# A change to a kernel

A Trainium2 kernel in raw Bass for eight cores. Each change is traced through the code before it is run; then its result is given, and at the end why.

## The inputs

From the reference program:

~~~python
kernel_name = 'mk_seq_postln_d4_jaxref_r8_7d17a3'
~~~

The reference program's inputs, by name, type and shape, before any split over the cores:

~~~text
L0_attn_x: float32 [16, 256, 128]
L0_attn_Wq: float32 [128, 128]
L0_attn_bq: float32 [128]
L0_attn_Wdown: float32 [128, 32]
L0_attn_bdown: float32 [32]
L0_attn_Wup: float32 [32, 256]
L0_attn_bup: float32 [256]
L0_attn_Wout: float32 [128, 128]
L0_attn_bout: float32 [128]
L0_ffn_wg1: float32 [128, 32]
L0_ffn_bg1: float32 [32]
L0_ffn_wg2: float32 [32, 8]
L0_ffn_w_in: float32 [8, 128, 256]
L0_ffn_w_out: float32 [8, 256, 128]
L1_attn_w_down_q: float32 [64, 128]
L1_attn_w_down_kv: float32 [64, 128]
L1_attn_w_up_q: float32 [1024, 64]
L1_attn_w_up_k: float32 [1024, 64]
L1_attn_w_up_v: float32 [1024, 64]
L1_attn_w_out: float32 [128, 1024]
L1_attn_ln_scale: float32 [128]
L1_attn_ln_bias: float32 [128]
L1_ffn_g_shared: float32 [128]
L1_ffn_W1_s: float32 [2, 128, 512]
L1_ffn_b1_s: float32 [2, 512]
L1_ffn_W2_s: float32 [2, 512, 128]
L1_ffn_b2_s: float32 [2, 128]
L1_ffn_g_routed: float32 [128]
L1_ffn_W1_r: float32 [8, 128, 512]
L1_ffn_b1_r: float32 [8, 512]
L1_ffn_W2_r: float32 [8, 512, 128]
L1_ffn_b2_r: float32 [8, 128]
L1_ffn_centroids: float32 [128, 8]
L2_attn_in_proj_w: float32 [512, 128]
L2_attn_conv_w: float32 [256, 4]
L2_attn_conv_b: float32 [256]
L2_attn_x_proj_w: float32 [40, 256]
L2_attn_dt_proj_w: float32 [256, 8]
L2_attn_dt_proj_b: float32 [256]
L2_attn_A_log: float32 [256, 16]
L2_attn_D: float32 [256]
L2_attn_out_proj_w: float32 [128, 256]
L2_ffn_shared_w1: float32 [512, 128]
L2_ffn_shared_w2: float32 [128, 512]
L2_ffn_experts_w1: float32 [8, 512, 128]
L2_ffn_experts_w2: float32 [8, 128, 512]
L2_ffn_gate_w: float32 [8, 128]
L3_attn_Wq: float32 [128, 128]
L3_attn_bq: float32 [128]
L3_attn_Wk: float32 [128, 128]
L3_attn_bk: float32 [128]
L3_attn_Wv: float32 [128, 128]
L3_attn_bv: float32 [128]
L3_attn_Wo: float32 [128, 128]
L3_attn_bo: float32 [128]
L3_ffn_w_gate: float32 [352, 128]
L3_ffn_w_up: float32 [352, 128]
L3_ffn_w_down: float32 [128, 352]
~~~

## The kernel

This version passes the check below. Parts that the changes do not touch are left out, as marked.

~~~python
from collections import namedtuple
from contextlib import ExitStack
import concourse.bass as bass
from concourse import mybir
F32, F32R, BF16 = mybir.dt.float32, mybir.dt.float32r, mybir.dt.bfloat16
ALU = mybir.AluOpType
ACT = mybir.ActivationFunctionType
AX = mybir.AxisListType
P = 128
NCORES = 8
SEQS, T, D = 16, 256, 128
S = SEQS // NCORES
NTOK = S * T
# ... lines 14 to 27 left out
        self.eng, self.sem, self.k = eng, sem, 0
# ... lines 29 to 36 left out
class Tail:
# ... lines 38 to 41 left out
        def sem(name):
            return prog.semaphore(f"{room.tag}_{name}{s}")
# ... lines 44 to 67 left out
    def act(self, act):
        act.wait_ge(self.xt_ps, 1)
        act.activation(self.prog.XH[:, self.cols], self.turn_ps, ACT.Copy).then_inc(self.xh_kept, 1)
# ... lines 71 to 75 left out
class Program:
# ... lines 77 to 163 left out
    def load_x(self, first):
        nc, I = self.nc, self.ins
# ... lines 166 to 177 left out
        def scalar(act):
            act.wait_ge(xt_loaded, 16)
            act.activation(self.XH[:], xt_in, ACT.Copy).then_inc(x_high, 1)
# ... lines 181 to 186 left out
    def head_attention(self, sb):
        nc, I, ps = self.nc, self.ins, self.ps
        H, DH, DL = 16, 8, 32
        SCALE = 1.0 / float(DH) ** 0.5
        def sem(name):
            return self.semaphore("a0_" + name)
# ... lines 193 to 209 left out
        def setup_scalar(act):
            act.wait_ge(w_loaded, 32)
            act.activation(wh[:], w_in[:], ACT.Copy)
            act.activation(uh[:], up_in[:], ACT.Copy).then_inc(split, 1)
# ... lines 214 to 218 left out
        def main(load):
# ... lines 220 to 225 left out
            bA, bB, bC, bD = ([ps[4 * s + n] for s in range(S)] for n in range(4))
# ... lines 227 to 232 left out
            by_pool = sem("pool_products_ready")
# ... lines 234 to 251 left out
            def gpsimd(pool, ahead):
# ... lines 253 to 260 left out
                qk_products(pool, s, t).then_inc(by_pool, 1)
# ... lines 262 to 268 left out
            def scalar(act, ahead):
                load.scalar(act)
                act.wait_ge(loaded, LOADED)
                for s in range(S):
                    act.wait_ge(lat_ps[s], 1)
                    act.activation(lat_h[s][:], bB[s][0:DL, 0:T], ACT.Identity, bias=vec[0:DL, 2:3]).then_inc(lat_half[s], 1)
                for s in range(S):
                    act.wait_ge(v_ps[s], 1)
                    act.activation(qkv[s][:, 2, :], bB[s][:, T:2 * T], ACT.Identity, bias=vec[:, 5:6]).then_inc(v_done[s], 1)
                for s in range(S):
                    for t in range(KC):
                        act.wait_ge(tok_ps[s], t + 1)
                        act.activation(tok[s][:, t, 0:2, :, :].rearrange("p k h d -> p (k h d)"),
                                       (bA, bC)[t][s][:, 0:2 * D], ACT.Copy).then_inc(tok_kept[s], 1)
                for s in range(S):
                    for t in range(KC):
                        act.wait_ge(vtok_ps[s], t + 1)
                        act.activation(tok[s][:, t, 2, :, :].rearrange("p h d -> p (h d)"),
                                       (bA, bC)[t][s][:, 2 * D:3 * D], ACT.Copy).then_inc(vtok_kept[s], 1)
# ... lines 288 to 292 left out
                for s in range(S):
                    act.wait_ge(ont_ps[s], 1)
                    act.activation(ot[s][:], bB[s][:, 0:T], ACT.Copy).then_inc(ont_kept[s], 1)
                for s in range(S):
                    tail[s].act(act)
            def tensor(pe, ahead):
# ... lines 299 to 302 left out
                for s in range(S):
                    xh, xl = self.XH[:, s * T:(s + 1) * T], self.XL[:, s * T:(s + 1) * T]
                    mm3(nc, bB[s][0:DL, 0:T], wh[:, 2 * D:NW], wl[:, 2 * D:NW], xh, xl).then_inc(lat_ps[s], 1)
# ... lines 306 to 309 left out
                for s in range(S):
                    pe.wait_ge(lat_split[s], 1)
                    for r, o_ in enumerate((bC[s][:, 0:T], bC[s][:, T:2 * T], bB[s][:, T:2 * T])):
# ... lines 313 to 330 left out
                for s in range(S):
                    pe.wait_ge(on_done[s], KC)
                    for t in range(KC):
                        m = nc.tensor.transpose(bB[s][:, t * P:(t + 1) * P],
# ... lines 335 to 344 left out
            def vector(dve, ahead):
# ... lines 346 to 350 left out
                for s in range(S):
                    dve.wait_ge(lat_half[s], 1)
                    v.scalar_tensor_tensor(lat_l[s][:], bB[s][0:DL, 0:T], vec[0:DL, 2:3], lat_h[s][:].bitcast(F32),
# ... lines 354 to 363 left out
                for s in range(S):
                    for t in range(KC):
                        hgd = prod[s][:, t, :].rearrange("p (h g d) -> p h g d", h=H, g=H)
                        if (s, t) == POOL_TILE:
                            dve.wait_ge(by_pool, 1)
# ... lines 369 to 396 left out
    def mixture(self, sb, router, act_fn, n_shared, ht, rms=False, biases=False, turned=True,
                high_by="scalar"):
        nc, I, ps, tag = self.nc, self.ins, self.ps, sb.tag
# ... lines 400 to 403 left out
        NB = NTOK
# ... lines 405 to 414 left out
        def sem(name):
            return self.semaphore(f"{tag}_{name}")
# ... lines 417 to 442 left out
        def setup_scalar(act):
            for e in range(EARLY):
                act.wait_ge(first_loaded[e], 16)
                act.activation(w_h[:, e, :], w_in[:, e, :], ACT.Copy).then_inc(first_high, 1)
            act.wait_ge(wr_loaded, 16 * len(loads))
            if biases:
                act.activation(b2h[:], b2[:], ACT.Copy)
            act.activation(wrh[:], wr_in[:], ACT.Copy).then_inc(wr_high, 1)
# ... lines 451 to 472 left out
        def main():
            V, ta, te, tb_, s1, s2 = (sb(n, [P, NTILE, NR]) for n in ("V", "ta", "te", "tb", "s1", "s2"))
            m1, m2 = sb("m1", [P, NTILE]), sb("m2", [P, NTILE])
            gst = sb("gst", [2 * GK, NB], F32R)
            hh, hl = sb("hh", [P, HR, NB], F32R), sb("hl", [P, HR, NB], F32R)
            gsb, tmp, acc = sb("gsb", [P, 2, NB]), sb("tmp", [P, 2, NB]), sb("acc", [P, NB])
            if router == "mlp":
                hid_r = sb("hid_r", [32, NB])
            if rms:
                st, mv, ve, rs, xn = (sb("st", [P, NTILE, 6]), sb("mv", [P, NTILE, 2]), sb("ve", [P, NTILE]),
                                      sb("rs", [P, NTILE]), sb("xn", [P, NTILE, D]))
                RH, RL = sb("RH", [P, 2, NB], F32R), sb("RL", [P, 2, NB], F32R)
# ... lines 485 to 506 left out
            def scalar_rounded(k):
                return sum(rounded_by_scalar(n) for n in range(k + 1))
            def pieces(k):
                return slice(k // 3, k // 3 + 1) if k and k % 3 == 0 else slice(0)
            def x_parts(e):
                if rms:
                    g = 0 if e < n_shared else 1
                    return RH[:, g, :], RL[:, g, :]
# ... lines 515 to 544 left out
            def scalar(act, ahead):
                def split(e):
# ... lines 547 to 550 left out
                    act.activation(w_h[:, e % WR, :], w_in[:, e % RAW, :], ACT.Copy).then_inc(w_high, 1)
# ... lines 552 to 559 left out
                if rms:
                    act.wait_ge(rnt_ps, 1)
                    for g in range(2):
                        act.activation(RH[:, g, :], ps[bG][:], ACT.Copy, scale=gains[:, g:g + 1]).then_inc(rh_done, 1)
                for k in range(NU):
# ... lines 565 to 570 left out
                    if rounded_by_scalar(k):
# ... lines 572 to 574 left out
                        act.activation(hh[:, k % HR, :], hidden, ACT.Copy).then_inc(h_high_act, 1)
                    if k == GT:
                        act.wait_ge(gt_ps, 1)
                        act.activation(gst[:], ps[bR][0:2 * GK, :], ACT.Copy).then_inc(gt_high, 1)
                    for r in range(NR):
                        if gate_at(r) == k:
# ... lines 581 to 583 left out
                            act.activation(gsb[:, r % 2, :], ps[bG][:], ACT.Copy).then_inc(gbc_kept, 1)
# ... lines 585 to 587 left out
                    if n_shared and k == n_shared * ht + LAG - 1:
# ... lines 589 to 592 left out
                        act.activation(acc[:], ps[bO[0]][:], ACT.Copy).then_inc(acc_done, 1)
# ... lines 594 to 689 left out
            def vector(dve, ahead):
# ... lines 691 to 756 left out
                def rms_low(g):
                    dve.wait_ge(rh_done, 2)
                    v.scalar_tensor_tensor(RL[:, g, :], ps[bG][:], gains[:, g:g + 1], RH[:, g, :].bitcast(F32),
# ... lines 760 to 814 left out
    def latent_attention(self, sb):
        nc, I, ps = self.nc, self.ins, self.ps
# ... lines 817 to 832 left out
        def sem(name):
            return self.semaphore("a1_" + name)
# ... lines 835 to 848 left out
        def setup_scalar(act):
            for n in range(NUP):
                act.wait_ge(up_loaded[n], 16)
                act.activation(UH[:, n, :], up_in[:, n, :], ACT.Copy).then_inc(up_high, 1)
            act.wait_ge(loaded, 80)
            act.activation(wdh[:], wd_in[:], ACT.Copy).then_inc(wd_high, 1)
# ... lines 855 to 867 left out
        def main():
# ... lines 869 to 945 left out
            def scalar(act, ahead):
                for j in range(0, RQK, HPB // HPC):
                    act.activation(KH[:, j:j + HPB // HPC, :, :].rearrange("p j u t -> p (j u) t"), sel[:], ACT.Copy)
                for i in range(S):
                    act.wait_ge(hf_done, i + 1)
                    act.activation(hh[:, i * T:(i + 1) * T], hf[:, i * T:(i + 1) * T], ACT.Copy).then_inc(hh_done, 1)
                for i in range(S):
                    act.wait_ge(c_ps, i + 1)
                    act.activation(C[:, :, i * T:(i + 1) * T], ps[bLAT[i]][:].rearrange("p (r t) -> p r t", r=2),
                                   ACT.Copy).then_inc(ch_done, 1)
# ... lines 956 to 960 left out
                def high(g, r):
# ... lines 962 to 965 left out
                    for u, rows in enumerate(HEAD_ROWS):
                        h = act.activation((QH, KH)[r][rows, g % RQK, u, :], qk[rows, m % RT, :], ACT.Copy)
                    h.then_inc(hi_done, 1)
                    if r:
                        if g >= RKC:
                            act.wait_ge(klow_done, g - RKC + 1)
                        act.activation(kc[:, g % RKC, :], qk[:, m % RT, :], ACT.Copy).then_inc(kc_done, 1)
                def turned(w):
# ... lines 974 to 978 left out
                    act.activation(ot[:, j:j + 2, :], ps[bOT[i]][:].rearrange("p (j t) -> p j t", j=2),
                                   ACT.Copy).then_inc(ot_kept, 1)
                act.wait_ge(zeroed, 2)
                for c in range(STEPS):
# ... lines 983 to 991 left out
                    if batch_at(c) is not None:
# ... lines 993 to 997 left out
                        for u, rows in enumerate(MAX_ROWS):
                            m = act.activation(QL[rows, j:j + 2, u, :], ps[bM][0:MR, 0:T].unsqueeze(1).broadcast_to([MR, 2, T]),
                                               ACT.Copy)
                        m.then_inc(nm_kept, 1)
                    for i, k, half in values_at(c):
# ... lines 1003 to 1006 left out
                        act.activation(va[:, k, half * 8:(half + 1) * 8, 0:DH], ps[bank][:].rearrange("p (h d) -> p h d", d=DH),
                                       ACT.Copy).then_inc(v_kept, 1)
# ... lines 1009 to 1168 left out
                dve.wait_ge(rs_done, 1)
                for t in range(NTILE):
                    m = v.tensor_scalar(xn[:, t * P:(t + 1) * P], self.X[:, t, :], mv[:, t, 0:1], rs[:, t:t + 1], ALU.subtract, ALU.mult)
                m.then_inc(xn_done, 1)
                dve.wait_ge(xnt_ps, 1)
                for i in range(S):
                    cols = slice(i * T, (i + 1) * T)
                    v.tensor_scalar(hf[:, cols], ps[bPRE][:, cols], ln[:, 0:1], ln[:, 1:2], ALU.mult, ALU.add).then_inc(hf_done, 1)
                for i in range(S):
                    cols = slice(i * T, (i + 1) * T)
                    dve.wait_ge(hh_done, i + 1)
                    v.tensor_tensor(hl[:, cols], hf[:, cols], hh[:, cols].bitcast(F32), ALU.subtract).then_inc(hl_done, 1)
                for i in range(S):
                    cols = slice(i * T, (i + 1) * T)
                    dve.wait_ge(ch_done, i + 1)
                    for r, rows in enumerate(LO_ROWS):
                        m = v.tensor_tensor(C[rows, r, cols], ps[bLAT[i]][rows, r * T:(r + 1) * T],
                                            C[rows, r, cols].bitcast(F32), ALU.subtract)
                    m.then_inc(cl_done, 1)
                def product(g, r):
                    m = 2 * g + r
                    dve.wait_ge(qk_ps, m + 1)
                    if m >= RT:
                        dve.wait_ge(add_done, m - RT + 1)
                    v.tensor_tensor(rt[:, m % RT, :], ps[bQK[r]][:], cs[:], ALU.mult).then_inc(rt_done, 1)
                def q_low(g):
                    dve.wait_ge(hi_done, 2 * g + 1)
                    if g == 0:
                        dve.wait_ge(zeroed, 2)
                    for u, rows in enumerate(HEAD_ROWS):
                        m = v.tensor_tensor(QL[rows, g % RQK, u, :], qk[rows, 2 * g % RT, :],
                                            QH[rows, g % RQK, u, :].bitcast(F32), ALU.subtract)
                    m.then_inc(qlow_done, 1)
                def maximum(g, u):
                    n = 2 * g + u
                    dve.wait_ge(s_ps, n + 1)
                    v.tensor_reduce(negm[:, n // HPB, :, n % HPB:n % HPB + 1], ps[bM][:].rearrange("p (t k) -> p t k", t=KC),
                                    AX.X, ALU.max, negate=True).then_inc(max_done, 1)
                def normalise(g):
                    i, j = divmod(g, NJ)
                    dve.wait_ge(pv_done, 2 * g + 2)
                    heads = ps[bPV[g % 2]][:, 0:KC * HPC * DV].rearrange("p (t u e) -> p t u e", t=KC, u=HPC)
                    if g:
                        dve.wait_ge(on_done, g)
                    v.reciprocal(rec[:], heads[:, :, :, DH]).then_inc(rec_done, 1)
                    dve.wait_ge(rec_done, g + 1)
                    if i:
                        dve.wait_ge(ot_ps, j // 2 + 1)
                    v.tensor_tensor(o[:, :, HPC * j:HPC * (j + 1), :], heads[:, :, :, 0:DH],
                                    rec[:].unsqueeze(3).broadcast_to([P, KC, HPC, DH]), ALU.mult).then_inc(on_done, 1)
                for c in range(STEPS):
                    x = c - MAX_LAG
                    if c < NG and not projected_early(c):
                        for r in range(2):
                            product(c, r)
                    if 0 <= x < NG:
                        maximum(x, 0)
                    if 1 <= c <= NG:
                        q_low(c - 1)
                    if 0 <= x < NG:
                        maximum(x, 1)
                    for n, y in enumerate(weighed_at(c)):
                        normalise(y)
                        if projected_early(c + 1):
                            product(c + 1, n)
                    if c == STATS0:
                        tail[0].dve_stats(dve, link)
                    if c == NORM0:
                        tail[0].dve_norm(dve)
                    if c == LOW0:
                        tail[0].dve_low(dve)
                    if c == NG + 1:
                        ahead(dve)
                tail[1].dve_stats(dve, link)
                tail[1].dve_norm(dve)
                tail[1].dve_low(dve)
            return Engines(sync, gpsimd, scalar, tensor, vector)
        return setup, main
    def selective_scan(self, sb):
        nc, I, ps = self.nc, self.ins, self.ps
# ... lines 1249 to 1255 stand in the diff
        w_in, wh, wl = sb("w_in", [P, 4 * P]), sb("wh", [P, 4 * P], F32R), sb("wl", [P, 4 * P], F32R)
        xp_w, dt_w, out_w = sb("xp_w", [P, NCH, P]), sb("dt_w", [P, NCH * P]), sb("out_w", [P, NCH, D])
        sel = sb("sel", [64, 2 * NST * P], F32R)
        cw, cvec, a_log, am = sb("cw", [P, NCH, KCONV]), sb("cvec", [P, NCH, 3]), sb("a_log", [P, NCH, NST]), sb("a", [P, NCH, NST])
        w_loaded, loaded, sel_loaded, w_high = (sem("weights_loaded"), sem("constants_loaded"), sem("selectors_loaded"),
                                                sem("weights_high"))
        loads = ((xp_w, "m2_xp"), (dt_w, "m2_dt"), (out_w, "m2_out"), (cw, "m2_cw"), (cvec, "m2_cvec"), (a_log, "m2_alog"))
        def setup_sync(sp):
            sp.dma_start(w_in[:], I["m2_w"]).then_inc(w_loaded, 16)
            for dst, src in loads:
                sp.dma_start(dst[:], I[src]).then_inc(loaded, 16)
        def setup_scalar(act):
            act.wait_ge(w_loaded, 16)
            act.activation(wh[:], w_in[:], ACT.Copy).then_inc(w_high, 1)
        def setup_gpsimd(pool):
            pool.dma_start(sel[:], I["m2_sel"]).then_inc(sel_loaded, 16)
            pool.wait_ge(w_high, 1)
            pool.tensor_tensor(wl[:], w_in[:], wh[:].bitcast(F32), ALU.subtract)
            pool.wait_ge(loaded, 16 * len(loads))
            pool.wait_ge(sel_loaded, 16)
        setup = Engines(setup_sync, setup_gpsimd, setup_scalar, idle, idle)
        def main():
            sz, xt, delta, dx, cv = (sb(n, [P, NCH, NB]) for n in ("sz", "xt", "delta", "dx", "cv"))
# ... lines 1279 to 1288 stand in the diff
            dbl_ps, dt_kept, bc_kept, bc_low, dp_ps = (sem("bcdt_ready"), sem("dt_kept"), sem("bc_high"), sem("bc_low"),
                                                       sem("dt_ready"))
            ab_done, en_done, rl_done, lw_done, dx_done = (sem("abs_done"), sem("exp_done"), sem("relu_done"), sem("ln_done"),
                                                           sem("delta_ready"))
# ... lines 1293 to 1298 stand in the diff
                ahead(sp)
# ... lines 1300 to 1306 stand in the diff
                        pool.wait_ge(sum_done, q - RC + 1)
                    pool.tensor_tensor(hc[:, q % RC, :], h[:, q % RH, :], cs[:, n % 2, :], ALU.mult).then_inc(hc_done, 1)
                for s in range(S):
                    tail[s].pool(pool)
            def scalar(act, ahead):
                for k in range(NCH):
                    act.wait_ge(xz_ps, NCH + k + 1)
                    act.activation(sz[:, k, :], ps[bZ[k]][:], ACT.Silu).then_inc(sz_done, 1)
                for k in range(NCH):
                    act.wait_ge(conv_done, k + 1)
                    act.activation(xt[:, k, :], cv[:, k, :], ACT.Silu, bias=cvec[:, k, 0:1]).then_inc(xt_done, 1)
                act.wait_ge(dbl_ps, 1)
                act.activation(dbl[DT, :], ps[bDBL][DT, :], ACT.Copy).then_inc(dt_kept, 1)
                act.activation(bc[0:32, :], ps[bDBL][0:32, :], ACT.Copy)
                act.activation(bc_hi[32:64, :], ps[bDBL][32:64, :], ACT.Copy).then_inc(bc_kept, 1)
                act.activation(am[:, 0, :], a_log[:, 0, :], ACT.Exp)
                ahead(act)
                for k in range(NCH):
                    act.wait_ge(dp_ps, k + 1)
                    act.activation(ab[:, k, :], ps[bDP[k]][:], ACT.Abs, bias=cvec[:, k, 1:2]).then_inc(ab_done, 1)
                for k in range(NCH):
                    act.wait_ge(ab_done, k + 1)
                    act.activation(en[:, k, :], ab[:, k, :], ACT.Exp, scale=-1.0).then_inc(en_done, 1)
                for k in range(NCH):
                    act.activation(rl[:, k, :], ps[bDP[k]][:], ACT.Relu, bias=cvec[:, k, 1:2]).then_inc(rl_done, 1)
                for k in range(NCH):
                    act.wait_ge(en_done, k + 1)
                    act.activation(lw[:, k, :], en[:, k, :], ACT.Ln, bias=1.0).then_inc(lw_done, 1)
                act.activation(am[:, 1, :], a_log[:, 1, :], ACT.Exp).then_inc(a_exp, 1)
                act.wait_ge(a_neg, 1)
                for q in range(NQ):
                    n, k = divmod(q, NCH)
                    if q < NCH:
                        act.wait_ge(dx_done, k + 1)
                    if q >= RA:
                        act.wait_ge(h_done, q - RA + 1)
                    act.activation(after_first(dA[q % RA]), after_first(delta[:, k, :]), ACT.Exp,
                                   scale=am[:, k, n:n + 1]).then_inc(dA_done, 1)
                    if k == 0:
                        act.wait_ge(c_ps, n + 1)
# ... lines 1347 to 1352 stand in the diff
                for bank, k in ((bX[0], 0), (bX[1], 1), (bZ[0], 2), (bZ[1], 3)):
                    s = slice(k * P, (k + 1) * P)
                    mm3(nc, ps[bank][:], wh[:, s], wl[:, s], self.XH[:], self.XL[:]).then_inc(xz_ps, 1)
                ahead(pe)
                for k in range(NCH):
                    pe.wait_ge(xt_done, k + 1)
                    m = nc.tensor.matmul(ps[bDBL][:], xp_w[:, k, :], xt[:, k, :], start=(k == 0), stop=(k == NCH - 1))
                m.then_inc(dbl_ps, 1)
                pe.wait_ge(dt_kept, 1)
                for k in range(NCH):
                    nc.tensor.matmul(ps[bDP[k]][:], dt_w[DT, k * P:(k + 1) * P], dbl[DT, :], start=True,
                                     stop=True).then_inc(dp_ps, 1)
# ... lines 1365 to 1371 stand in the diff
                    if n >= 2:
                        pe.wait_ge(c_kept, n - 1)
                    nc.tensor.matmul(ps[bC[n % 2]][:], sel[:, (NST + n) * P:(NST + n + 1) * P], bc[:], start=True,
                                     stop=True).then_inc(c_ps, 1)
                broadcast(0)
                broadcast(1)
                pe.wait_ge(sz_done, NCH)
                for q in range(NQ):
                    n, k = divmod(q, NCH)
                    if k == 0 and n + 2 < NST:
                        broadcast(n + 2)
                    pe.wait_ge(hc_done, q + 1)
                    nc.tensor.matmul(ps[bY[k]][:], self.idF[:], hc[:, q % RC, :], start=(n == 0),
                                     stop=(n == NST - 1)).then_inc(sum_done, 1)
                for s in range(S):
                    pe.wait_ge(y_done, s + 1)
                    for t in range(KC):
                        for k in range(NCH):
                            m = nc.tensor.matmul(tail[s].out_ps[:, t * P:(t + 1) * P],
                                                 y[:, k, s * T + t * P:s * T + (t + 1) * P], out_w[:, k, :],
                                                 start=(k == 0), stop=(k == NCH - 1))
                    m.then_inc(tail[s].y_ps, 1)
                for s in range(S):
                    tail[s].pe(pe)
            def vector(dve, ahead):
                v = nc.vector
                link = Chain(dve, chain)
                for k in range(NCH):
                    dve.wait_ge(xz_ps, k + 1)
                    src, dst = (t.rearrange("p (s t) -> p s t", s=S) for t in (ps[bX[k]][:], cv[:, k, :]))
                    link(v.tensor_scalar(dst, src, cw[:, k, KCONV - 1:KCONV], None, ALU.mult))
                    for back in range(1, KCONV):
                        w = cw[:, k, KCONV - 1 - back:KCONV - back]
                        m = v.scalar_tensor_tensor(dst[:, :, back:], src[:, :, 0:T - back], w, dst[:, :, back:], ALU.mult, ALU.add)
                        if back < KCONV - 1:
                            link(m)
                    m.then_inc(conv_done, 1)
                ahead(dve)
                dve.wait_ge(bc_kept, 1)
                v.tensor_tensor(bc[32:64, :], ps[bDBL][32:64, :], bc_hi[32:64, :].bitcast(F32), ALU.subtract).then_inc(bc_low, 1)
                for k in range(NCH):
                    dve.wait_ge(en_done, k + 1)
                    v.tensor_scalar(one[:, k, :], en[:, k, :], 1.0, 1.0, ALU.add, ALU.subtract).then_inc(one_done, 1)
                for k in range(NCH):
                    dve.wait_ge(rl_done, k + 1)
                    v.tensor_tensor(rl[:, k, :], rl[:, k, :], en[:, k, :], ALU.add).then_inc(sp_step, 1)
                for k in range(NCH):
                    dve.wait_ge(one_done, k + 1)
                    dve.wait_ge(sp_step, k + 1)
                    v.tensor_tensor(rl[:, k, :], rl[:, k, :], one[:, k, :], ALU.subtract).then_inc(sp_step, 1)
                for k in range(NCH):
                    dve.wait_ge(lw_done, k + 1)
                    dve.wait_ge(sp_step, NCH + k + 1)
                    v.tensor_tensor(delta[:, k, :], rl[:, k, :], lw[:, k, :], ALU.add).then_inc(delta_done, 1)
                for k in range(NCH):
                    dve.wait_ge(delta_done, k + 1)
                    v.tensor_tensor(dx[:, k, :], delta[:, k, :], xt[:, k, :], ALU.mult).then_inc(dx_done, 1)
                    if k == 0:
                        dve.wait_ge(rl_done, NCH)
                        for bank in dA:
                            v.memset(bank[:, 0:NB:T], 0.0)
                        dve.wait_ge(a_exp, 1)
                        v.tensor_scalar(am[:], am[:], -1.0, None, ALU.mult).then_inc(a_neg, 1)
                def inputs(q):
                    n, k = divmod(q, NCH)
                    if q < NCH:
                        dve.wait_ge(dx_done, k + 1)
                    dve.wait_ge(b_ps, n + 1)
                    if q >= RD:
# ... lines 1441 to 1450 stand in the diff
                    v.tensor_tensor_scan(h[:, q % RH, :], dA[q % RA], dbu[:, q % RD, :], 0.0, ALU.mult, ALU.add).then_inc(h_done, 1)
                dve.wait_ge(sum_done, NQ)
                for s in range(S):
                    cols = slice(s * T, (s + 1) * T)
                    for k in range(NCH):
                        m = v.scalar_tensor_tensor(y[:, k, cols], xt[:, k, cols], cvec[:, k, 2:3], ps[bY[k]][:, cols],
                                                   ALU.mult, ALU.add)
                    link(m)
                    v.tensor_tensor(y[:, :, cols], y[:, :, cols], sz[:, :, cols], ALU.mult).then_inc(y_done, 1)
                for s in range(S):
                    tail[s].dve_stats(dve, link)
                for s in range(S):
                    tail[s].dve_norm(dve)
                for s in range(S):
                    tail[s].dve_low(dve)
            return Engines(sync, gpsimd, scalar, tensor, vector)
        return setup, main
    def window_attention(self, sb):
        nc, I, ps = self.nc, self.ins, self.ps
        W, H = 3, 16
        DH = D // H
        SCALE = 1.0 / 8.0 ** 0.5
        PAST = -1e30
        def sem(name):
            return self.semaphore("a3_" + name)
        def both(make, name, *a):
            return [make(f"{name}{s}", *a) for s in range(S)]
        w_in = sb("w_in", [P, 3 * D])
        wh, wl = sb("wh", [P, 3 * D], F32R), sb("wl", [P, 3 * D], F32R)
        wo, bo, one_row = sb("wo", [P, D]), sb("bo", [1, D]), sb("one_row", [1, P])
        vec, heads = sb("vec", [P, 3]), sb("heads", [P, P])
        kp, vp = both(sb, "kp", [P, W - 1 + T]), both(sb, "vp", [P, W - 1 + T])
        w_loaded, loaded, w_high = sem("weights_loaded"), sem("constants_loaded"), sem("weights_high")
        def setup_sync(sp):
            sp.dma_start(w_in[:], I["a3_w"]).then_inc(w_loaded, 16)
            rest = ((wo, "a3_wo"), (bo, "a3_bo"), (vec, "a3_vec"), (heads, "a3_heads"), (one_row, "one_row"))
            for dst, src in rest:
                sp.dma_start(dst[:], I[src]).then_inc(loaded, 16)
            sp.wait_ge(loaded, 16 * len(rest))
        def setup_scalar(act):
            act.wait_ge(w_loaded, 16)
            act.activation(wh[:], w_in[:], ACT.Copy).then_inc(w_high, 1)
        def setup_gpsimd(pool):
            for s in range(S):
                pool.memset(kp[s][:, 0:W - 1], 0.0)
                pool.memset(vp[s][:, 0:W - 1], 0.0)
            pool.wait_ge(w_high, 1)
            pool.tensor_tensor(wl[:], w_in[:], wh[:].bitcast(F32), ALU.subtract)
        setup = Engines(setup_sync, setup_gpsimd, setup_scalar, idle, idle)
        def main():
            q = both(sb, "q", [P, T])
            prod, e, pv = both(sb, "prod", [P, W, T]), both(sb, "e", [P, W, T]), both(sb, "pv", [P, W, T])
            m, den, o, on = (both(sb, n, [P, T]) for n in ("m", "den", "o", "on"))
            rec, recw = both(sb, "rec", [P, KC, H]), both(sb, "recw", [P, KC, H, DH])
            bA, bB, bC, bD = [ps[0], ps[4]], [ps[1], ps[5]], [ps[2], ps[6]], [ps[3], ps[7]]
            tail = [Tail(self, sb, s, bB[s][:, T:2 * T], None) for s in range(S)]
            qk_ps, v_ps, qk_kept, v_kept = both(sem, "qk_ready"), both(sem, "v_ready"), both(sem, "qk_kept"), both(sem, "v_kept")
            prod_done, prod2_done, s_ps, shifted = (both(sem, "products"), both(sem, "products2"), both(sem, "scores_ready"),
                                                    both(sem, "shifted"))
            exp_done, pv_done, on_done = both(sem, "exp_done"), both(sem, "pv_products"), both(sem, "normalised")
            den_done, dent_ps, inverted, rec_done, rec_ps = (both(sem, "sums_ready"), both(sem, "sumsT_ready"),
                                                             both(sem, "sums_inverted"), both(sem, "inverses_widened"),
                                                             both(sem, "inversesT_ready"))
            pv0_done, o_done = both(sem, "pv_products0"), both(sem, "heads_ready")
            chain = sem("dve_chain")
            def sync(sp, ahead):
                ahead(sp)
            def gpsimd(pool, ahead):
                for s in range(S):
                    pool.wait_ge(qk_kept[s], 1)
                    pool.tensor_tensor(prod[s][:, 2, :], q[s][:], kp[s][:, 0:T], ALU.mult).then_inc(prod2_done[s], 1)
                for s in range(S):
                    pool.wait_ge(exp_done[s], 1)
                    pool.wait_ge(v_kept[s], 1)
                    pool.tensor_tensor(pv[s][:, 2, :], e[s][:, 2, :], vp[s][:, 0:T], ALU.mult)
                    pool.tensor_tensor(pv[s][:, 1, :], e[s][:, 1, :], vp[s][:, 1:T + 1], ALU.mult).then_inc(pv_done[s], 1)
                for s in range(S):
                    tail[s].pool(pool)
                ahead(pool)
            def scalar(act, ahead):
# ... lines 1531 to 1534 left out
                for s in range(S):
                    act.wait_ge(v_ps[s], 1)
                    act.activation(vp[s][:, W - 1:], bB[s][:, 0:T], ACT.Identity, bias=vec[:, 2:3]).then_inc(v_kept[s], 1)
# ... lines 1538 to 1541 left out
            def tensor(pe, ahead):
# ... lines 1543 to 1547 left out
                for s in range(S):
                    xh, xl = self.XH[:, s * T:(s + 1) * T], self.XL[:, s * T:(s + 1) * T]
                    mm3(nc, bB[s][:, 0:T], wh[:, 2 * D:], wl[:, 2 * D:], xh, xl).then_inc(v_ps[s], 1)
# ... lines 1551 to 1568 left out
                for s in range(S):
                    pe.wait_ge(on_done[s], 1)
                    for t in range(KC):
                        out = bB[s][:, T + t * P:T + (t + 1) * P]
# ... lines 1573 to 1617 left out
    def fp4_mlp(self, sb):
        nc, I, ps = self.nc, self.ins, self.ps
        BL = 16
        NI = 352
        NCH = (NI + P - 1) // P
# ... lines 1623 to 1630 left out
        def sem(name):
            return self.semaphore("f3_" + name)
# ... lines 1633 to 1718 left out
        def main():
# ... lines 1720 to 1728 left out
            xqt_ps, xqt_kept, gu_ps, silu_done, h_done = (both(sem, "xqT_ready"), both(sem, "xqT_kept"), both(sem, "gate_up_ready"),
                                                         both(sem, "silu_done"), both(sem, "h_done"))
# ... lines 1731 to 1747 left out
            def scalar(act, ahead):
# ... lines 1749 to 1751 left out
                act.activation(wg[:], ps[1][:, 0:NIP], ACT.Copy)
                act.activation(wu[:], ps[2][:, 0:NIP], ACT.Copy)
                act.activation(wd[:], ps[3][:, 0:NIP].rearrange("p (c d) -> p c d", c=NCH), ACT.Copy).then_inc(w_kept, 1)
                def input_turned(s):
                    act.wait_ge(xqt_ps[s], 1)
                    act.activation(xqt[s][:], bank[s][0][:, 0:T], ACT.Copy).then_inc(xqt_kept[s], 1)
# ... lines 1758 to 1766 left out
                for s in range(S):
                    act.wait_ge(ss_done[s], 1)
                    act.wait_ge(h_done[s], 1)
                    sign(act, s, h[s][:], NH, sign_done)
                for s in range(S):
                    act.wait_ge(hqt_ps[s], 1)
                    act.activation(hqt[s][:, 0:2, :], bank[s][0][:].rearrange("p (c t) -> p c t", c=2), ACT.Copy)
                    act.activation(hqt[s][:, 2, :], bank[s][1][:, 0:T], ACT.Copy).then_inc(hqt_kept[s], 1)
# ... lines 1775 to 1812 left out
            def vector(dve, ahead):
# ... lines 1814 to 1830 left out
                for s in range(S):
# ... lines 1832 to 1834 left out
                    m.then_inc(h_done[s], 1)
                for s in range(S):
                    dve.wait_ge(h_done[s], 1)
# ... lines 1838 to 1940 left out
def kernel(**inputs):
# ... lines 1942 to 1944 left out
    weights = layout_weights(inputs)
    x = np.asarray(inputs["L0_attn_x"]).reshape(NCORES, NTOK, D)
# ... lines 1947 to 1954 left out
~~~

## The check

Each version is built for the chip and then run in the instruction-level simulator with its race detector on. The run must end, and the outputs must be finite and agree with the reference within bounds. A version can fail by a data race, a semaphore race, a deadlock, NaN or inf, wrong values, a read of memory that it has not written, or a refusal by the build. The simulator fills memory that was never written with NaN and refuses most reads of bytes that still belong to an earlier tile.

## Change 1, to the kernel above

~~~diff
--- before.py
+++ after.py
@@ -1249,7 +1249,7 @@
         NST, KCONV, NCH = 16, 4, 2
         NB = NTOK
         NQ = NST * NCH
-        RA, RD, RH, RC = 2, 3, 4, 3
+        RA, RD, RH, RC = 2, 4, 4, 3
         DT = slice(64, 96)
         def sem(name):
             return self.semaphore("m2_" + name)
@@ -1279,10 +1279,17 @@
             bc, bc_hi, dbl = sb("bc", [64, NB], F32R), sb("bc_hi", [64, NB], F32R), sb("dbl", [P, NB])
             ab, en, rl, one, lw = (sb(n, [P, NCH, NB]) for n in ("abs", "en", "relu", "one", "log"))
             dbu, h, hc, cs = (sb(n, [P, k, NB]) for n, k in (("dbu", RD), ("h", RH), ("hc", RC), ("cs", 2)))
+            bs = sb("bs", [P, NB])
             y = sb("gated", [P, NCH, NB])
             bX, bZ, bDBL, bDP, bB, bC, bY = (4, 7), (5, 6), 0, (4, 7), (0, 1), (2, 3), (5, 6)
             tail = [Tail(self, sb, s, ps[bank][:, 0:T], ps[bank][:, T:2 * T]) for s, bank in zip(range(S), (7, 4))]
             dA = [ps[bank][:] for bank in bDP]
+            def input_by_pool(q):
+                return q % (2 * NCH) == 2 * NCH - 1
+            def inputs_by_vector(q):
+                return sum(not input_by_pool(n) for n in range(q))
+            def inputs_by_pool(q):
+                return q - inputs_by_vector(q)
             def after_first(t):
                 return t.rearrange("p (s t) -> p s t", s=S)[:, :, 1:]
             xz_ps, sz_done, conv_done, xt_done = sem("xz_ready"), sem("z_silu"), sem("conv_done"), sem("x_silu")
@@ -1293,6 +1300,7 @@
             b_ps, c_ps, c_kept = sem("b_broadcast"), sem("c_broadcast"), sem("c_kept")
             dA_done, dbu_done, h_done, hc_done, sum_done = (sem("decay_ready"), sem("input_ready"), sem("state_ready"),
                                                            sem("readout_ready"), sem("readout_summed"))
+            b_kept, dbu_pool = sem("b_kept"), sem("input_by_pool")
             one_done, sp_step, delta_done = sem("one_plus_exp"), sem("softplus_step"), sem("softplus_done")
             y_done, chain, a_exp, a_neg = sem("gated_ready"), sem("dve_chain"), sem("a_exp"), sem("a_negated")
             def sync(sp, ahead):
@@ -1300,7 +1308,12 @@
             def gpsimd(pool, ahead):
                 ahead(pool)
                 for q in range(NQ):
-                    n = q // NCH
+                    n, ahead_q = q // NCH, q + 2
+                    if ahead_q < NQ and input_by_pool(ahead_q):
+                        pool.wait_ge(b_kept, inputs_by_pool(ahead_q) + 1)
+                        if ahead_q >= RD:
+                            pool.wait_ge(h_done, ahead_q - RD + 1)
+                        pool.tensor_tensor(dbu[:, ahead_q % RD, :], dx[:, ahead_q % NCH, :], bs[:], ALU.mult).then_inc(dbu_pool, 1)
                     pool.wait_ge(h_done, q + 1)
                     pool.wait_ge(c_kept, n + 1)
                     if q >= RC:
@@ -1347,6 +1360,12 @@
                         if n >= 2:
                             act.wait_ge(hc_done, 2 * n - 2)
                         act.activation(cs[:, n % 2, :], ps[bC[n % 2]][:], ACT.Copy).then_inc(c_kept, 1)
+                    by_pool = q + 1
+                    if k == 0 and input_by_pool(by_pool):
+                        act.wait_ge(dbu_done, inputs_by_vector(by_pool))
+                        if inputs_by_pool(by_pool):
+                            act.wait_ge(dbu_pool, inputs_by_pool(by_pool))
+                        act.activation(bs[:], ps[bB[n % 2]][:], ACT.Copy).then_inc(b_kept, 1)
                 for s in range(S):
                     tail[s].act(act)
             def tensor(pe, ahead):
@@ -1365,7 +1384,9 @@
                 pe.wait_ge(bc_low, 1)
                 def broadcast(n):
                     if n >= 2:
-                        pe.wait_ge(dbu_done, 2 * n - 2)
+                        pe.wait_ge(dbu_done, inputs_by_vector(2 * n - 2))
+                        if inputs_by_pool(2 * n - 2):
+                            pe.wait_ge(b_kept, inputs_by_pool(2 * n - 2))
                     elif n == 1:
                         pe.wait_ge(bc_kept, 1)
                     nc.tensor.matmul(ps[bB[n % 2]][:], sel[:, n * P:(n + 1) * P], bc[:], start=True, stop=True).then_inc(b_ps, 1)
@@ -1441,10 +1462,14 @@
                         dve.wait_ge(h_done, q - RD + 1)
                     v.tensor_tensor(dbu[:, q % RD, :], dx[:, k, :], ps[bB[n % 2]][:], ALU.mult).then_inc(dbu_done, 1)
                 inputs(0)
+                inputs(1)
                 for q in range(NQ):
-                    if q + 1 < NQ:
-                        inputs(q + 1)
-                    dve.wait_ge(dbu_done, q + 1)
+                    if q + 2 < NQ and not input_by_pool(q + 2):
+                        inputs(q + 2)
+                    if input_by_pool(q):
+                        dve.wait_ge(dbu_pool, inputs_by_pool(q + 1))
+                    else:
+                        dve.wait_ge(dbu_done, inputs_by_vector(q + 1))
                     dve.wait_ge(dA_done, q + 1)
                     if q >= RH:
                         dve.wait_ge(hc_done, q - RH + 1)
~~~

### Trace

1. Hunks in diff order.
 - `RA, RD, RH, RC = 2, 4, 4, 3`: `dbu` goes from 3 slots to 4.
 - New SBUF tensor `bs` `[P, NB]`; helpers `input_by_pool`, `inputs_by_vector`, `inputs_by_pool`.
 - New semaphores `b_kept`, `dbu_pool`.
 - gpsimd: some `dbu` products move to Pool, two steps ahead.
 - scalar: copies `ps[bB[n % 2]]` to `bs`, then increments `b_kept`.
 - tensor: `broadcast` waits on new counts of `dbu_done`, and on `b_kept`.
 - vector: `inputs(1)` moves up front, the lead becomes two steps, and the scan waits on `dbu_done` or `dbu_pool`.

2. Helper values. NCH=2, NST=16, NQ=32. `q % (2 * NCH) == 2 * NCH - 1` picks q = 3, 7, ..., 31, eight of them, all with k=1 and odd n. `inputs_by_vector` gives 2 at 2, 3 at 3, 3 at 4, 5 at 6, 6 at 7, 6 at 8, 24 at 31 and 24 at 32. `inputs_by_pool` gives 0 at 3, 1 at 4, 1 at 7, 2 at 8, 7 at 31 and 8 at 32. The Vector engine makes 24 increments of `dbu_done` and Pool 8 of `dbu_pool`. Each of those semaphores, like `b_kept`, has a single incrementing engine.

3. The `dbu` slots. Pool's q is always 3 mod 4, so Pool writes only slot 3; Vector inputs take slots 0, 1 and 2. Could Pool overwrite a slot being scanned? For ahead_q=7 it waits `pool.wait_ge(h_done, ahead_q - RD + 1)`, that is 4, so the scan of q=3 is complete. For ahead_q=31 it waits 28, the scan of q=27. On Vector, `inputs(4)` waits h_done 1 before writing slot 0, and `inputs(30)` waits 27 (scan 26, same slot 2). Slot reuse closes.

4. The scan's read of `dbu`. For q=2 the wait is dbu_done >= `inputs_by_vector(3)` = 3, covering inputs 0, 1, 2. For q=4 it is `inputs_by_vector(5)` = 4, and the fourth increment is input 4. For q=3 it is dbu_pool >= 1; for q=31, dbu_pool >= 8. Increments come from one engine's in-order work, and the Trainium skill's VectorE page asks for a semaphore on same-engine read-after-write; the wait is still there. Every scan has its own input.

5. `bs` write. Scalar reaches `if k == 0 and input_by_pool(by_pool)` at q = 2, 6, ..., 30, where n = 1, 3, ..., 15, so the bank is `bB[1]` = 1. Has the broadcast landed? At q=2 it waits dbu_done >= 3, including input 2, which itself waited b_ps >= 2. At q=6 it waits dbu_done >= 6 (inputs 0, 1, 2, 4, 5, 6); input 6 waited b_ps >= 4. At q=30 it waits 24; input 30 waited b_ps >= 16. So the bank holds B of the right n in each case.

6. Bank collision on bank 1. The Trainium skill's PSUM page says that ScalarE and VectorE reads of one bank and quadrant collide even read against read. At q=6 the only Vector reader of that broadcast is input 6, complete by the dbu_done wait; input 7 no longer reads PSUM. Can the next Vector reader, input 10, start early? It waits b_ps >= 6, and broadcast(5) waits `b_kept` >= `inputs_by_pool(8)` = 2, which is the Scalar copy at q=6 finished. Closed on both sides.

7. Tensor writes over the B banks. broadcast(2) at PE q=0: dbu_done >= 2, no pool wait; bank 0 readers 0 and 1 are done. broadcast(3) at q=2: dbu_done >= 3 and b_kept >= 1; bank 1 readers are input 2 and the copy. broadcast(4): dbu_done >= `inputs_by_vector(6)` = 5, covering inputs 4 and 5. broadcast(15) at q=26: dbu_done >= 21 and b_kept >= 7. Input 26 is the 21st Vector input, and the seventh copy is the one for q=27, so the counts are exact.

8. `bs` overwrite. There is one buffer. The copy at q=6 waits dbu_pool >= `inputs_by_pool(7)` = 1, so the product for q=3 has completed. At q=30 it waits 7, the product for q=27. Pool in turn waits b_kept >= `inputs_by_pool(ahead_q) + 1`: 1 for 3, 2 for 7, 8 for 31. The read and the next write alternate strictly.

9. Does Pool see `dx[:, 1, :]`? Pool has no direct dx_done wait. The b_kept increment follows dbu_done >= 3, and Vector issued input 1 only after `dve.wait_ge(dx_done, k + 1)` with value 2. The chain dx, Vector, dbu_done, Scalar, b_kept, Pool orders the read. `dx` is not rewritten in the loop.

10. Deadlock at the start. Vector runs inputs 0, 1 and, at q=0, 2; broadcasts 0 and 1 are issued up front and need neither. Scalar q=0 and q=1 need no h_done. Scans 0 and 1 run. Scalar q=2 waits h_done 1 and c_ps 2, then dbu_done 3: all reachable, so b_kept reaches 1. Pool at q=1 waits b_kept 1 before the readout of q=1; only readout 0 precedes it. Does Scalar's copy need readout 1? With n=1 the `hc_done` wait is skipped. Vector q=2 issues input 4, needing b_ps 3; PE broadcast(2) needs dbu_done 2 and c_kept 1. No cycle.

11. Deadlock in the middle. Pool q=5 waits b_kept 2 after issuing readouts 0 to 4, so hc_done can reach 5. Scalar q=6 needs h_done 5, c_ps 4, hc_done `2 * n - 2` = 4, dbu_done 6 and dbu_pool 1. Input 6 is issued at Vector q=4, before scan 4, and needs b_ps 4; broadcast(3) at PE q=2 needs hc_done 2 behind it, plus b_kept 1. Scan 4 needs hc_done 1. Then scans 5 and 6 need hc_done 2 and 3, and scan 7 needs dbu_pool 2 and hc_done 4. Pool q=5 also needs h_done 4. All precede the blocked readout 5.

12. Deadlock at the end. Pool q=29 waits b_kept 8 with readouts 0 to 28 issued. Scalar q=30 needs h_done 29, hc_done 28, dbu_done 24 and dbu_pool 7. Input 30 is issued at Vector q=28 and needs b_ps 16; broadcast(15) at PE q=26 needs hc_done 26. Readout 28 may need sum_done 26, which PE supplies. Vector q=30 skips because 32 < NQ is false; q=29 skips since 31 is Pool's. The loop drains.

13. Legality and values. Pool's product reads `dx`, `bs` and writes `dbu`, all SBUF, so the rule that GpSimd cannot touch PSUM is kept. The Scalar copy is PSUM to SBUF in fp32 with `ACT.Copy`; `bs` is fp32, and the product has the same operands as before. Pool neighbours: the dbu product and the following `hc` product share no data, and cores work on their own partitions. Growth is 2 KiB for the slot and 2 KiB for `bs` per partition; the total and the number of semaphores in use cannot be formed, since the allocator lines are left out.

14. Weighing. The riskiest new access is Scalar's read of bank 1 beside Vector's reads and PE's rewrite; `act.wait_ge(dbu_done, inputs_by_vector(by_pool))` and `pe.wait_ge(b_kept, inputs_by_pool(2 * n - 2))` close it. No printed line leads to a fault; the residue is the unseen space and semaphore budget. The forecast is a pass.

Verdict before the run: it passes the check (chance of passing: 88 in 100).

### Result

The version passed the check. It also gave the right result on a Trainium2 chip.

## Why change 1 passed

A near version failed with a data race:

~~~text
PsumBankConflict: PSUM bank conflict (core 0): Activation READ(bank1) and the earlier DVE READ(bank1) both use PSUM bank 1, partitions 0-31, and nothing orders them: the earlier instruction is DVE instruction #479 and engine Activation is only synchronized with DVE instructions through #478.
Prior Instruction I-4314 : DVE TensorTensor wait:S[m2_b_broadcast]>=2 out=[dt.float32@m2_dbu_set+1024:[[2048, 128], [1, 512]]] in=[dt.float32@m2_dx_set:[[1024, 128], [1, 512]], dt.float32@bank1_set:[[512, 128], [1, 512]]] op=AluOpType.mult  update:S[m2_input_ready]++1
[cut]
~~~

From that version to this one:

~~~diff
--- before.py
+++ after.py
@@ -1363,5 +1363,5 @@
                     by_pool = q + 1
                     if k == 0 and input_by_pool(by_pool):
-                        act.wait_ge(b_ps, n + 1)
+                        act.wait_ge(dbu_done, inputs_by_vector(by_pool))
                         if inputs_by_pool(by_pool):
                             act.wait_ge(dbu_pool, inputs_by_pool(by_pool))
@@ -1463,7 +1463,8 @@
                     v.tensor_tensor(dbu[:, q % RD, :], dx[:, k, :], ps[bB[n % 2]][:], ALU.mult).then_inc(dbu_done, 1)
                 inputs(0)
+                inputs(1)
                 for q in range(NQ):
-                    if q + 1 < NQ and not input_by_pool(q + 1):
-                        inputs(q + 1)
+                    if q + 2 < NQ and not input_by_pool(q + 2):
+                        inputs(q + 2)
                     if input_by_pool(q):
                         dve.wait_ge(dbu_pool, inputs_by_pool(q + 1))
~~~

The likeliest break is bank 1, `ps[bB[1]]`: Vector reads it for `q` = 2, 6, ..., 30, and Scalar now reads it too for its copy into `bs`. The PSUM page says two engines on one bank and quadrant collide, read against read included, so waiting for the broadcast alone is not enough.

Here Scalar at `q` = 2 waits `act.wait_ge(dbu_done, inputs_by_vector(by_pool))`, that is 3, and the third increment is input 2. At `q` = 6 the value is 6, ending with input 6. On the other side `pe.wait_ge(b_kept, inputs_by_pool(2 * n - 2))` holds the next broadcast into bank 1, and with it Vector's next read, until the copy is done.

The near version had `act.wait_ge(b_ps, n + 1)` there. That orders Scalar after the matmul only. The message names the Vector product: `m2_b_broadcast` >= 2, output at `m2_dbu_set+1024`, slot 2, so input 2. Scalar was synchronized through DVE #478, and this product is #479. The new wait covers it. The other hunk also orders this pair: with the lead of two steps, input 2 stands before scan 0 in Vector's queue, and Scalar at `q` = 2 already waits for scan 0 through `act.wait_ge(h_done, q - RA + 1)`. The run therefore does not show which of the two hunks was needed. The rule comes from the skill page; the checker's message applies the same rule.

The trace in hindsight. The forecast was right. Step 6 decided it, with step 5: the count 3 at `q` = 2 and 6 at `q` = 6 include the Vector read of bank 1, and the near version's message names that pair of readers. Recounted: `inputs_by_vector(28)` is 21, `inputs_by_pool(31)` is 7, `broadcast(15)` waits `b_kept` 7, and Pool's last wait is `b_kept` 8. Step 13 left the SBUF total and semaphore count open because the allocator lines are left out; the pass settles that doubt for the build. The run also found none of the deadlocks that steps 10 to 12 tested.

To carry over. When a PSUM bank that one engine reads gets a second reader on another engine, check that the second waits for the first reader's completion, not just for the matmul that filled the bank, and that the refill waits for both.
